# A change to a kernel

A Trainium2 kernel in raw Bass for eight cores. Each change is traced through the code before it is run; then its result is given, and at the end why.

## The inputs

From the reference program:

~~~python
kernel_name = 'mk_recurrent_d1_jaxref_2048_d39b8a'
def setup_inputs(seed: int = 0):
    np.random.seed(seed)
    _w = jnp.asarray
    def _L0_attn_setup():
        import jax, jax.numpy as jnp
        import numpy as np
        B, L, C, K = (4, 1024, 32, 64)
        key = jax.random.key(seed)
        k1, k2, k3, k4, k5 = jax.random.split(key, 5)
        scale = 1.0 / np.sqrt(K)
        return {'x': jax.random.normal(k1, (B, L, C * K), dtype=jnp.float32), 'Wqkv': jax.random.normal(k2, (C, K, 3 * K), dtype=jnp.float32) * scale, 'bqkv': jax.random.normal(k3, (C, 3 * K), dtype=jnp.float32) * 0.02, 'Wout': jax.random.normal(k4, (K, K), dtype=jnp.float32) * scale, 'bout': jax.random.normal(k5, (K,), dtype=jnp.float32) * 0.02}
    _L0_attn_in = _L0_attn_setup()
    def _L0_ffn_setup():
        import jax, jax.numpy as jnp
        import numpy as np
        HIDDEN = 2048
        INTER = 8192
        B, S = (4, 1024)
        def _qmatmul(x, w_int8, scale):
            y = jnp.einsum('bsh,ho->bso', x, w_int8.astype(x.dtype))
            return y * scale
        key = jax.random.key(seed)
        ks = jax.random.split(key, 7)
        x = jax.random.normal(ks[0], (B, S, HIDDEN), dtype=jnp.float32)
        w_gate = jax.random.randint(ks[1], (HIDDEN, INTER), -128, 128, dtype=jnp.int32).astype(jnp.int8)
        w_up = jax.random.randint(ks[2], (HIDDEN, INTER), -128, 128, dtype=jnp.int32).astype(jnp.int8)
        w_down = jax.random.randint(ks[3], (INTER, HIDDEN), -128, 128, dtype=jnp.int32).astype(jnp.int8)
        s_gate = jax.random.uniform(ks[4], (INTER,), dtype=jnp.float32) * 0.02 + 0.001
        s_up = jax.random.uniform(ks[5], (INTER,), dtype=jnp.float32) * 0.02 + 0.001
        s_down = jax.random.uniform(ks[6], (HIDDEN,), dtype=jnp.float32) * 0.02 + 0.001
        return {'x': x, 'w_gate': w_gate, 'w_up': w_up, 'w_down': w_down, 's_gate': s_gate, 's_up': s_up, 's_down': s_down}
    _L0_ffn_in = _L0_ffn_setup()
    _d = {
        "L0_attn_x": _L0_attn_in["x"],
        "L0_attn_Wqkv": _L0_attn_in["Wqkv"],
        "L0_attn_bqkv": _L0_attn_in["bqkv"],
        "L0_attn_Wout": _L0_attn_in["Wout"],
        "L0_attn_bout": _L0_attn_in["bout"],
        "L0_ffn_w_gate": _L0_ffn_in["w_gate"],
        "L0_ffn_w_up": _L0_ffn_in["w_up"],
        "L0_ffn_w_down": _L0_ffn_in["w_down"],
        "L0_ffn_s_gate": _L0_ffn_in["s_gate"],
        "L0_ffn_s_up": _L0_ffn_in["s_up"],
        "L0_ffn_s_down": _L0_ffn_in["s_down"],
    }
    _x0 = _d["L0_attn_x"]
    _d["L0_attn_x"] = jax.random.normal(jax.random.fold_in(jax.random.key(seed), 1), (4, 4096, 2048), dtype=_x0.dtype)
    del _x0
    return _d
~~~

## The kernel

This version passes the check below. Parts that the changes do not touch are left out, as marked.

~~~python
import numpy as np
import concourse.bass as bass
import concourse.mybir as mybir
from concourse.bass_utils import run_bass_kernel_spmd
from contextlib import ExitStack
F32 = mybir.dt.float32
BF16 = mybir.dt.bfloat16
I8 = mybir.dt.int8
AF = mybir.ActivationFunctionType
ALU = mybir.AluOpType
N_CORES = 8
D = 2048
CH = 16
NE = 32
M = 64
J = 16
NTOK = 2048
TT = 512
NTT = NTOK // TT
NS = NTOK // 64
NG = NS * 8
NU = M * NTT
NB = NTT * 4 * 4 * 4
EPS = 1e-5
def host_pack(inputs):
# ... lines 26 to 59 left out
    sd_col = np.ascontiguousarray(sd.reshape(J, 128).T)
    return x, dict(wqkv_pk=wqkv_pk, bqkv_col=bqkv_col, wout_pk=wout_pk, bout_col=bout_col,
                   wgu_pk=wgu_pk, wd_pk=wd_pk, sg_col=sg_col, su_col=su_col, sd_col=sd_col)
MF = 12
UNITS = ([(m, tt, tt * MF + m) for tt in range(NTT) for m in range(MF)]
         + [(m, tt, 3 * MF + m) for m in range(MF, M - 2) for tt in range(NTT)]
         + [(m, tt, 3 * MF + m) for tt in range(NTT) for m in (M - 2, M - 1)])
LOADS = {ld: m for m, tt, ld in UNITS}
NLD = len(LOADS)
LAST_OF_LD = {ld: u for u, (m, tt, ld) in enumerate(UNITS)}
U0 = 4
NSLOT = NU + NB // 2
SLOW = 12
RATE = 1.399
Q_SLOT = 28
def by_dve(x):
    return x % 8 in (1, 3, 4, 5, 7)
def dve_chunks(x):
    return len([1 for i in range(x) if by_dve(i)])
def ln_slot(ti):
    return 2 + 2 * (ti - 4)
def slot_of(t):
    return U0 + 2 * t if t < SLOW else U0 + 2 * SLOW + int((t - SLOW) * RATE)
GROUPS_AT = [[] for _ in range(NSLOT + 1)]
for _t in range(NG + 5):
    GROUPS_AT[slot_of(_t)].append(_t)
def build_program():
    nc = bass.Bass("TRN2", target_bir_lowering=False)
    x_tm = nc.dram_tensor("x_tm", [NTOK, D], F32, kind="ExternalInput").ap()
    x_fm = nc.dram_tensor("x_fm", [D, NTOK], F32, kind="ExternalInput").ap()
    wqkv_in = nc.dram_tensor("wqkv_pk", [128, 48 * 128], F32, kind="ExternalInput").ap()
    bqkv_in = nc.dram_tensor("bqkv_col", [128, 48], F32, kind="ExternalInput").ap()
    wout_in = nc.dram_tensor("wout_pk", [128, 64], F32, kind="ExternalInput").ap()
    bout_in = nc.dram_tensor("bout_col", [128, 1], F32, kind="ExternalInput").ap()
    wgu_in = nc.dram_tensor("wgu_pk", [M, 128, 2 * CH * 128], I8, kind="ExternalInput").ap()
    wd_in = nc.dram_tensor("wd_pk", [J, 128, M * 128], I8, kind="ExternalInput").ap()
    sg_in = nc.dram_tensor("sg_col", [128, M], F32, kind="ExternalInput").ap()
    su_in = nc.dram_tensor("su_col", [128, M], F32, kind="ExternalInput").ap()
    sd_in = nc.dram_tensor("sd_col", [128, J], F32, kind="ExternalInput").ap()
    y_fm = nc.dram_tensor("y_fm", [D, NTOK], F32, kind="ExternalOutput").ap()
    fuse_d = nc.dram_tensor("fuse_d", [NTT, 128, M * TT], BF16, kind="Internal").ap()
    qkv_d = nc.dram_tensor("qkv_d", [NS, 128, 64 * 64], BF16, kind="Internal").ap()
    s_d = nc.dram_tensor("s_d", [NS, 128, J * 64], BF16, kind="Internal").ap()
    with ExitStack() as ctx:
        def sb(name, shape, dt):
            return ctx.enter_context(nc.sbuf_tensor(name, shape, dt))
        def sem(name):
            return ctx.enter_context(nc.semaphore(name))
        xn = sb("xn", [128, CH * NTOK], BF16)
        wring = sb("wring", [128, 2 * 4096], BF16)
        E_b = sb("E_b", [128, 6 * 4096], BF16)
        zl1 = sb("zl1", [128, 2048], BF16)
# ... lines 112 to 116 left out
        sig = sb("sig", [128, 3 * TT], BF16)
        gs = sb("gs", [128, 4 * TT], BF16)
        us = sb("us", [128, 3 * TT], BF16)
        wqkv_b = sb("wqkv_b", [128, 48 * 128], BF16)
        wout_b = sb("wout_b", [128, 64], BF16)
        ident = sb("ident", [128, 128], BF16)
        s_stage = sb("s_stage", [128, 2 * J * 64], BF16)
        fin = sb("fin", [128, 4096], F32)
        xnb1 = sb("xnb1", [128, D], BF16)
        lnz = sb("lnz", [128, 2 * 128], F32)
        rz = sb("rz", [128, 2 * 128], BF16)
# ... lines 128 to 139 left out
        lnv = sb("lnv", [128, 2], F32)
        rstd = sb("rstd", [128, 2], F32)
        nb = sb("nb", [128, 2], F32)
        pb = [ctx.enter_context(nc.psum_tensor(f"pb{i}", [128, 512], F32)) for i in range(8)]
        e_f32 = E_b[:].bitcast(F32)
        fin_bf = fin[:].bitcast(BF16)
        xt = ([e_f32[:, i * 2048:(i + 1) * 2048] for i in range(4)]
              + [fin[:, (i % 2) * 2048:(i % 2 + 1) * 2048] for i in range(12)])
        xnb = [qkv[:, i * 2048:(i + 1) * 2048] for i in range(4)] + [xnb1[:, :]] * 12
        def stage(f):
            if f < 12:
                return E_b[:, f * 2048:(f + 1) * 2048]
            return fin_bf[:, (f % 4) * 2048:(f % 4 + 1) * 2048]
        xfin = [fin[:, i * 512:(i + 1) * 512] for i in range(4)]
        sfin = [fin_bf[:, 4096 + i * 2048:4096 + (i + 1) * 2048] for i in range(2)]
        d_small = sem("d_small")
        d_wqkv = [sem(f"d_wqkv{i}") for i in range(3)]
        d_wout = sem("d_wout")
        d_x = [sem(f"d_x{i}") for i in range(6)]
        d_w = [sem(f"d_w{i}") for i in range(2)]
        d_wd = [sem(f"d_wd{i}") for i in range(4)]
        d_fst = [sem(f"d_fst{i}") for i in range(4)]
        d_sp0 = sem("d_spf")
        d_sp = [sem(f"d_sp{i}") for i in range(4)]
        d_acc = [sem(f"d_acc{i}") for i in range(6)]
        d_sub = [sem(f"d_sub{i}") for i in range(2)]
        d_s = [sem(f"d_s{i}") for i in range(2)]
        d_fq = [sem(f"d_fq{i}") for i in range(4)]
        d_sfin = [sem(f"d_sfin{i}") for i in range(2)]
        d_xfin = [sem(f"d_xfin{i}") for i in range(4)]
        d_y = [sem(f"d_y{i}") for i in range(4)]
        g_ident = sem("g_ident")
        a_ln = sem("a_ln")
        a_xt = sem("a_xt")
        a_q = sem("a_q")
        a_ffn = sem("a_ffn")
        a_exp = sem("a_exp")
        a_rz = sem("a_rz")
        a_s = sem("a_s")
        a_dn = sem("a_dn")
        v_const = sem("v_const")
        v_bn = sem("v_bn")
        v_xt = sem("v_xt")
        v_q = sem("v_q")
        v_max = sem("v_max")
        v_S = sem("v_S")
        v_msub = sem("v_msub")
        v_l1 = sem("v_l1")
        v_l2 = sem("v_l2")
        v_l3 = sem("v_l3")
        v_u = sem("v_u")
        v_uE = sem("v_uE")
        v_fuse = sem("v_fuse")
        v_fa = sem("v_fa")
        v_fin = sem("v_fin")
        p_t = sem("p_t")
        p_q = sem("p_q")
        p_ffn = sem("p_ffn")
        p_z = sem("p_z")
        p_ctx = sem("p_ctx")
        p_wd = sem("p_wd")
        def j_of(n):
            return n % 16
        def x_sem(ti):
            return d_x[ti] if ti < 4 else d_x[4 + ti % 2]
        def spills_before(f):
            return 16 * (6 * (f // 12 - 1) + (0, 4, 5)[f % 12 // 4])
        def x_count(ti):
            return 16 if ti < 4 else 16 * ((ti - 4) // 2 + 1)
        def t_bank(ti, f):
            return pb[(4 * ti + f) % 8] if ti < 4 else pb[7]
        def t_fill(u):
            return [(ti, f) for ti in range(4, 16) for f in range(4) if ln_slot(ti) + 2 + f // 2 == u]
        def gs_out(n):
            if n < 48:
                return gs[:, (n % 3) * TT:(n % 3 + 1) * TT]
            return wqkv_b[:, (n % 12) * TT:(n % 12 + 1) * TT]
        def sync_engine(e):
            for dst, src in ((bias_c, bqkv_in), (bout_c, bout_in), (sg_c, sg_in), (su_c, su_in), (sd_c, sd_in)):
                e.dma_start(out=dst[:], in_=src).then_inc(d_small, 16)
            def spill(sp):
                tt, f = sp // 12, sp % 12
                done = d_sp0 if tt == 0 else d_sp[sp % 4]
                e.wait_ge(a_q, 4 * (sp + 1) - dve_chunks(min(4 * (sp + 1), 48)))
                if tt == 0:
                    e.wait_ge(v_q, dve_chunks(4 * (sp + 1)))
                dst = qkv_d[tt * 8:(tt + 1) * 8].rearrange("s p f -> p s f")
                src = stage(sp).rearrange("p (s f) -> p s f", s=8)
                if f < 4:
                    for h in (0, 1):
                        for r in (0, 1):
                            o = (16 * h + 4 * f) * 64
                            e.dma_start(out=dst[64 * r:64 * r + 64, :, o:o + 256],
                                        in_=src[64 * h:64 * h + 64]).then_inc(done, 16)
                else:
                    o = (f + 4) * 256
                    e.dma_start(out=dst[:, :, o:o + 256], in_=src).then_inc(done, 16)
            def load_sub(s):
                tt = s // 8
                if s >= 2:
                    e.wait_ge(v_u, 8 * (s - 1))
                if tt == 0:
                    e.wait_ge(d_sp0, 16 * 24)
                else:
                    for i in range(4):
                        e.wait_ge(d_sp[i], 16 * 6 * tt)
                e.dma_start(out=qkv[:, (s % 2) * 4096:(s % 2 + 1) * 4096], in_=qkv_d[s]).then_inc(d_sub[s % 2], 16)
            def store_fuse(u):
                m, tt = UNITS[u][:2]
                e.wait_ge(v_fuse, 2 * (u + 1))
                e.dma_start(out=fuse_d[tt, :, m * TT:(m + 1) * TT],
                            in_=gs[:, (u % 4) * TT:(u % 4 + 1) * TT]).then_inc(d_fst[u % 4], 16)
            def store_s(s):
                e.wait_ge(a_s, 2 * (s + 1))
                e.dma_start(out=s_d[s], in_=s_stage[:, (s % 2) * 1024:(s % 2 + 1) * 1024]).then_inc(d_s[s % 2], 16)
            def load_fuse(tt, q):
                if tt == 0:
                    last = max(u for u, (m, t, ld) in enumerate(UNITS) if t == 0 and m // 16 == q)
                    for i in range(4):
                        n = len([u for u in range(last + 1) if u % 4 == i])
                        e.wait_ge(d_fst[i], 16 * n)
                    e.wait_ge(p_ffn, NU - 8 + 2 * (q + 1))
                else:
                    if q == 0 and tt == 1:
                        for i in range(4):
                            e.wait_ge(d_fst[i], 16 * len([u for u in range(NU) if u % 4 == i]))
                    e.wait_ge(p_wd, ((tt - 1) * 4 + 3) * 16 + q * 4 + 4)
                e.dma_start(out=xn[:, q * 8192:(q + 1) * 8192],
                            in_=fuse_d[tt, :, q * 8192:(q + 1) * 8192]).then_inc(d_fq[q], 16)
            def load_sfin(gr):
                tt, jg = gr // 4, gr % 4
                if gr >= 2:
                    e.wait_ge(v_fin, 8 * (gr - 1))
                e.wait_ge(d_s[0], 16 * 4 * (tt + 1))
                e.wait_ge(d_s[1], 16 * 4 * (tt + 1))
                e.dma_start(
                    out=sfin[gr % 2].rearrange("p (s f) -> p s f", s=8),
                    in_=s_d[tt * 8:(tt + 1) * 8, :, jg * 256:(jg + 1) * 256].rearrange("s p f -> p s f"),
                ).then_inc(d_sfin[gr % 2], 16)
            def load_xfin(n):
                tt, j = n // J, j_of(n)
                if n >= 4:
                    e.wait_ge(d_y[n % 4], 16 * (n // 4))
                e.dma_start(out=xfin[n % 4],
                            in_=x_fm[j * 128:(j + 1) * 128, tt * TT:(tt + 1) * TT]).then_inc(d_xfin[n % 4], 16)
            def store_y(n):
                tt, j = n // J, j_of(n)
                e.wait_ge(v_fin, 2 * (n + 1))
                e.dma_start(out=y_fm[j * 128:(j + 1) * 128, tt * TT:(tt + 1) * TT],
                            in_=xfin[n % 4]).then_inc(d_y[n % 4], 16)
            for u in range(NSLOT + 4):
                if u < 3:
                    for sp in range(4 * u, 4 * u + 4):
                        spill(sp)
                if u == 3:
                    load_sub(0)
                    load_sub(1)
                if 2 <= u < NU + 2:
                    store_fuse(u - 2)
                X = 48 + u - 1 - Q_SLOT
                if 48 <= X < 192 and X % 4 == 3:
                    spill(X // 4)
                for s in range(2, NS):
                    if slot_of(8 * (s - 1) + 3) + 1 == u:
                        load_sub(s)
                for s in range(NS):
                    if slot_of(8 * s + 12) + 1 == u:
                        store_s(s)
                for q in range(4):
                    if u == NU - 8 + 2 * q + 2:
                        load_fuse(0, q)
                if u >= NU:
                    b0 = 2 * (u - NU)
                    tt, jg, q = b0 // 64, b0 // 16 % 4, b0 // 4 % 4
                    if jg == 3 and b0 % 4 == 2 and tt < 3:
                        load_fuse(tt + 1, q)
                    gr = b0 // 16
                    if b0 % 16 == 0 and gr < 12:
                        load_sfin(gr)
                    if b0 == 8:
                        for n in range(4):
                            load_xfin(n)
                    if b0 % 16 in (0, 2, 4, 6) and 1 <= gr <= 12:
                        n = 4 * (gr - 1) + b0 % 16 // 2
                        store_y(n)
                        load_xfin(n + 4)
            load_sfin(12)
            load_sfin(13)
            for gr in range(12, 16):
                for n in range(4 * gr, 4 * gr + 4):
                    store_y(n)
                    if n + 4 < 64:
                        load_xfin(n + 4)
                if gr + 2 < 16:
                    load_sfin(gr + 2)
            for i in range(4):
                e.wait_ge(d_y[i], 16 * 16)
        def scalar_engine(e):
            def norm(ti):
                b = ti % 2
                e.activation(lnv[:, b:b + 1], mv[:, 2 * b + 1:2 * b + 2], AF.Ln,
                             bias=eps_c[:, :])._wait_ge(v_bn, 6 * (ti + 1)).then_inc(a_ln, 1)
                e.activation(rstd[:, b:b + 1], lnv[:, b:b + 1], AF.Exp,
                             scale=-0.5)._wait_ge(a_ln, 4 * ti + 1).then_inc(a_ln, 1)
                e.activation(nb[:, b:b + 1], nmean[:, b:b + 1], AF.Identity,
                             scale=rstd[:, b:b + 1])._wait_ge(a_ln, 4 * ti + 2).then_inc(a_ln, 1)
                if ti >= 5:
                    e.wait_ge(p_t, 4 * ti)
                e.activation(xnb[ti], xt[ti], AF.Identity, bias=nb[:, b:b + 1],
                             scale=rstd[:, b:b + 1])._wait_ge(a_ln, 4 * ti + 3).then_inc(a_ln, 1)
            def evict_t(ti, f):
                o = ti // 4 * 8192 + f * 4 * TT
                dst = xn[:, o:o + 4 * TT].rearrange("p (c n) -> p c n", c=4)
                e.activation(dst[:, :, (ti % 4) * 128:(ti % 4 + 1) * 128],
                             t_bank(ti, f)[:, 0:512].rearrange("p (c n) -> p c n", c=4),
                             AF.Copy)._wait_ge(p_t, 4 * ti + f + 1).then_inc(a_xt, 1)
            def evict_q(X):
                x, f = X % 48, X // 4
                if x % 4 == 0 and f >= 16:
                    e.wait_ge(d_sp[f % 4], spills_before(f))
                bank = pb[4 + X % 4] if X < 48 else pb[7]
                dst = stage(f).rearrange("p (s c n) -> p s c n", s=8, c=4)[:, :, x % 4, :]
                e.activation(dst, bank[:, 0:512].rearrange("p (s n) -> p s n", s=8), AF.Identity,
                             bias=bias_c[:, x:x + 1],
                             scale=0.125 if 16 <= x < 32 else 1.0)._wait_ge(p_q, X + 1).then_inc(a_q, 1)
            def evict_unit(u):
                m, b, g, r = UNITS[u][0], u % 2, u % 4, u % 3
                e_b = e32[:, b * TT:(b + 1) * TT]
                gate, up = pb[2 * b][:, 0:TT], pb[2 * b + 1][:, 0:TT]
                e.wait_ge(p_ffn, u + 1)
                o = e.activation(e_b, gate, AF.Relu, bias=lim_c[:, :], scale=sg_c[:, m:m + 1])
                if u >= 2:
                    o._wait_ge(a_ffn, 6 * (u - 1))
                o.then_inc(a_ffn, 1)
                o = e.activation(gs[:, g * TT:(g + 1) * TT], gate, AF.Identity, scale=sg_c[:, m:m + 1])
                if u >= 4:
                    o._wait_ge(d_fst[g], 16 * (u // 4))
                o.then_inc(a_ffn, 1)
                e.activation(e_b, e_b, AF.Exp, bias=lim_c[:, :],
                             scale=-1.0)._wait_ge(a_ffn, 6 * u + 1).then_inc(a_ffn, 1)
                o = e.activation(us[:, r * TT:(r + 1) * TT], up, AF.Identity, scale=su_c[:, m:m + 1])
                if u >= 3:
                    o._wait_ge(v_fuse, 2 * (u - 2))
                o.then_inc(a_ffn, 1)
                e.activation(e_b, e_b, AF.Ln, bias=ones_c[:, :])._wait_ge(a_ffn, 6 * u + 3).then_inc(a_ffn, 1)
                e.activation(sig[:, r * TT:(r + 1) * TT], e_b, AF.Exp,
                             scale=-1.0)._wait_ge(a_ffn, 6 * u + 5).then_inc(a_ffn, 1)
            def evict_down(n):
                j, b = j_of(n), n % 2
                e_b = e32[:, b * TT:(b + 1) * TT]
                bank = pb[n % 4][:, 0:TT]
                e.wait_ge(p_wd, (n // 4) * 16 + 13 + n % 4)
                if n >= 2:
                    e.wait_ge(v_fa, n - 1)
                if n < 3:
                    e.wait_ge(v_fuse, 2 * NU)
                    e.wait_ge(d_fst[n], 16 * len([u for u in range(NU) if u % 4 == n]))
                elif n < 48:
                    e.wait_ge(v_fin, 2 * (n - 2))
                elif n < 60:
                    e.wait_ge(p_q, 192)
                else:
                    e.wait_ge(v_fin, 2 * (n - 11))
                o = e.activation(e_b, bank, AF.Relu, bias=lim_c[:, :], scale=sd_c[:, j:j + 1])
                if n >= 2:
                    o._wait_ge(a_dn, 5 * (n - 1))
                o.then_inc(a_dn, 1)
                e.activation(gs_out(n), bank, AF.Identity, scale=sd_c[:, j:j + 1]).then_inc(a_dn, 1)
                e.activation(e_b, e_b, AF.Exp, bias=lim_c[:, :],
                             scale=-1.0)._wait_ge(a_dn, 5 * n + 1).then_inc(a_dn, 1)
                e.activation(e_b, e_b, AF.Ln, bias=ones_c[:, :])._wait_ge(a_dn, 5 * n + 3).then_inc(a_dn, 1)
                e.activation(sig[:, b * TT:(b + 1) * TT], e_b, AF.Exp,
                             scale=-1.0)._wait_ge(a_dn, 5 * n + 4).then_inc(a_dn, 1)
            def recip(t):
                z = (t % 2) * 128
                e.activation(lnz[:, z:z + 128], pb[6][:, z:z + 128], AF.Ln)._wait_ge(p_z, t + 1).then_inc(a_rz, 1)
                if t >= 2:
                    e.wait_ge(v_u, t - 1)
                e.activation(rz[:, z:z + 128], lnz[:, z:z + 128], AF.Exp,
                             scale=-1.0)._wait_ge(a_rz, 2 * t + 1).then_inc(a_rz, 1)
            def exp_group(t):
                ev = E_b[:, (t % 6) * 4096:(t % 6 + 1) * 4096]
                e.activation(ev, ev, AF.Exp)._wait_ge(v_msub, t + 1).then_inc(a_exp, 1)
            def evict_s(s):
                if s >= 2:
                    e.wait_ge(d_s[s % 2], 16 * (s // 2))
                for h in (0, 1):
                    o = (s % 2) * 1024 + h * 512
                    e.activation(s_stage[:, o:o + 512], pb[4 + h][:, 0:512], AF.Identity,
                                 bias=bout_c[:, :])._wait_ge(p_ctx, 8 * (s + 1)).then_inc(a_s, 1)
            e.wait_ge(v_const, 3)
            norm(0)
# ... lines 432 to 438 left out
            for u in range(NSLOT + 1):
                X = 48 + u - 1 - Q_SLOT
                if 48 <= X < 192:
                    evict_q(X)
                if 1 <= u <= NU:
                    evict_unit(u - 1)
                if u < 3:
# ... lines 446 to 451 left out
                for ti in range(4, 16):
                    if ln_slot(ti) + 1 == u:
                        norm(ti)
                if u > NU:
                    for b in (2 * (u - 1 - NU), 2 * (u - 1 - NU) + 1):
                        if b // 4 % 4 == 3:
                            evict_down(b // 16 * 4 + b % 4)
                for t in GROUPS_AT[u]:
                    if 0 <= t - 2 < NG:
                        recip(t - 2)
                    if t < NG:
                        exp_group(t)
                    if t >= 5 and (t - 5) % 8 == 7:
# ... lines 465 to 468 left out
        def vector_engine(e):
# ... lines 470 to 472 left out
            def stats(ti):
                b = ti % 2
                e.wait_ge(x_sem(ti), x_count(ti))
                if ti >= 2:
                    e.wait_ge(a_ln, 4 * (ti - 1))
                for c in range(4):
                    e.bn_stats(bst[:, b * 24 + c * 6:b * 24 + c * 6 + 6],
                               xt[ti][:, c * 512:(c + 1) * 512]).then_inc(v_bn, 1)
                e.bn_aggr(mv[:, 2 * b:2 * b + 2],
                          bst[:, b * 24:(b + 1) * 24])._wait_ge(v_bn, 6 * ti + 4).then_inc(v_bn, 1)
                e.tensor_scalar_mul(nmean[:, b:b + 1], mv[:, 2 * b:2 * b + 1],
                                    -1.0)._wait_ge(v_bn, 6 * ti + 5).then_inc(v_bn, 1)
            def evict_t(ti, f):
                o = ti // 4 * 8192 + f * 4 * TT
                dst = xn[:, o:o + 4 * TT].rearrange("p (c n) -> p c n", c=4)
                e.tensor_copy(dst[:, :, (ti % 4) * 128:(ti % 4 + 1) * 128],
                              t_bank(ti, f)[:, 0:512].rearrange("p (c n) -> p c n", c=4),
                              )._wait_ge(p_t, 4 * ti + f + 1).then_inc(v_xt, 1)
            def evict_q(x):
                f = x // 4
                dst = stage(f).rearrange("p (s c n) -> p s c n", s=8, c=4)[:, :, x % 4, :]
                src = pb[4 + x % 4][:, 0:512].rearrange("p (s n) -> p s n", s=8)
                if 16 <= x < 32:
                    o = e.tensor_scalar(dst, src, 0.125, bias_c[:, x:x + 1], ALU.mult, ALU.add)
                else:
                    o = e.tensor_scalar(dst, src, bias_c[:, x:x + 1], None, ALU.add)
                o._wait_ge(p_q, x + 1).then_inc(v_q, 1)
            def fuse_gate(u):
                b, g = u % 3, u % 4
                g_v = gs[:, g * TT:(g + 1) * TT]
                e.tensor_tensor(g_v, g_v, sig[:, b * TT:(b + 1) * TT],
                                ALU.mult)._wait_ge(a_ffn, 6 * (u + 1)).then_inc(v_fuse, 1)
            def fuse_up(u):
                b, g = u % 3, u % 4
                g_v = gs[:, g * TT:(g + 1) * TT]
                e.tensor_tensor(g_v, g_v, us[:, b * TT:(b + 1) * TT],
                                ALU.mult)._wait_ge(v_fuse, 2 * u + 1).then_inc(v_fuse, 1)
            def gate_out(n):
                b = n % 2
                e.tensor_tensor(gs_out(n), gs_out(n), sig[:, b * TT:(b + 1) * TT],
                                ALU.mult)._wait_ge(a_dn, 5 * (n + 1)).then_inc(v_fa, 1)
            def final(n):
                gr = n // 4
                s_v = sfin[gr % 2].rearrange("p (s j n) -> p s j n", s=8, j=4)[:, :, n % 4, :]
                e.wait_ge(d_sfin[gr % 2], 16 * (gr // 2 + 1))
                g_3 = gs_out(n).rearrange("p (s n) -> p s n", s=8)
                e.tensor_tensor(g_3, g_3, s_v, ALU.mult)._wait_ge(v_fa, n + 1).then_inc(v_fin, 1)
                e.wait_ge(d_xfin[n % 4], 16 * (n // 4 + 1))
                e.tensor_tensor(xfin[n % 4], gs_out(n), xfin[n % 4],
                                ALU.add)._wait_ge(v_fin, 2 * n + 1).then_inc(v_fin, 1)
            def maxima(s):
                o = (s % 2) * 4096
                w = 13 * s
                k3 = qkv[:, o:o + 2048]
                e.wait_ge(d_sub[s % 2], 16 * (s // 2 + 1))
                if s:
                    e.wait_ge(v_l2, 8 * s - 1)
                    e.wait_ge(v_msub, 8 * s)
                hi, lo = zl1[:, 0:1024], zl1[:, 1024:2048]
                e.tensor_tensor(hi, k3[:, 0:1024], k3[:, 1024:2048], ALU.max).then_inc(v_max, 1)
                e.tensor_tensor(lo, k3[:, 0:1024], k3[:, 1024:2048], ALU.min).then_inc(v_max, 1)
                for i, n in enumerate((512, 256, 128, 64)):
                    e.tensor_tensor(hi[:, 0:n], hi[:, 0:n], hi[:, n:2 * n],
                                    ALU.max)._wait_ge(v_max, w + 2 * i + 1).then_inc(v_max, 1)
                    e.tensor_tensor(lo[:, 0:n], lo[:, 0:n], lo[:, n:2 * n],
                                    ALU.min)._wait_ge(v_max, w + 2 * i + 2).then_inc(v_max, 1)
                q3 = qkv[:, o + 2048:o + 3072].rearrange("p (i n) -> p i n", i=CH)
                hb = hi[:, 0:64].unsqueeze(1).broadcast_to([128, CH, 64])
                lb = lo[:, 0:64].unsqueeze(1).broadcast_to([128, CH, 64])
                m3 = smax[:, :].rearrange("p (i n) -> p i n", i=CH)
                t3 = zl2[:, 0:1024].rearrange("p (i n) -> p i n", i=CH)
                if s:
                    e.wait_ge(v_l3, 8 * s - 1)
                e.tensor_tensor(m3, q3, hb, ALU.mult)._wait_ge(v_max, w + 9).then_inc(v_max, 1)
                e.tensor_tensor(t3, q3, lb, ALU.mult)._wait_ge(v_max, w + 10).then_inc(v_max, 1)
                e.tensor_tensor(m3, m3, t3, ALU.max)._wait_ge(v_max, w + 12).then_inc(v_max, 1)
            def scores(t):
                s, i = t // 8, t % 8
                o = (s % 2) * 4096
                ev = E_b[:, (t % 6) * 4096:(t % 6 + 1) * 4096].rearrange("p (i e n) -> p i e n", i=2, e=NE)
                q4 = qkv[:, o + 2048 + i * 128:o + 2048 + (i + 1) * 128].rearrange(
                    "p (i n) -> p i n", i=2).unsqueeze(2).broadcast_to([128, 2, NE, 64])
                k4 = qkv[:, o:o + 2048].rearrange("p (e n) -> p e n", e=NE).unsqueeze(1).broadcast_to(
                    [128, 2, NE, 64])
                if t >= 6:
                    e.wait_ge(p_ctx, t - 5)
                e.tensor_tensor(ev, q4, k4, ALU.mult).then_inc(v_S, 1)
            def subtract(t):
                s, i = t // 8, t % 8
                ev = E_b[:, (t % 6) * 4096:(t % 6 + 1) * 4096].rearrange("p (i e n) -> p i e n", i=2, e=NE)
                m4 = smax[:, i * 128:(i + 1) * 128].rearrange(
                    "p (i n) -> p i n", i=2).unsqueeze(2).broadcast_to([128, 2, NE, 64])
                if i == 0:
                    e.wait_ge(v_max, 13 * (s + 1))
                e.tensor_tensor(ev, ev, m4, ALU.subtract)._wait_ge(v_S, t + 1).then_inc(v_msub, 1)
            def halve1(t):
                ev = E_b[:, (t % 6) * 4096:(t % 6 + 1) * 4096].rearrange("p (i f) -> p i f", i=2)
                l1 = zl1[:, :].rearrange("p (i f) -> p i f", i=2)
                if t:
                    e.wait_ge(v_l2, t)
                if t % 8 == 7 and t + 1 < NG:
                    e.wait_ge(v_max, 13 * ((t + 1) // 8 + 1))
                e.tensor_tensor(l1, ev[:, :, 0:1024], ev[:, :, 1024:2048],
                                ALU.add)._wait_ge(a_exp, t + 1).then_inc(v_l1, 1)
            def halve2(t):
                l1 = zl1[:, :].rearrange("p (i f) -> p i f", i=2)
                l2 = zl2[:, :].rearrange("p (i f) -> p i f", i=2)
                if t:
                    e.wait_ge(v_l3, t)
                e.tensor_tensor(l2, l1[:, :, 0:512], l1[:, :, 512:1024],
                                ALU.add)._wait_ge(v_l1, t + 1).then_inc(v_l2, 1)
            def halve3(t):
                l2 = zl2[:, :].rearrange("p (i f) -> p i f", i=2)
                l3 = zl3[:, (t % 2) * 512:(t % 2 + 1) * 512].rearrange("p (i f) -> p i f", i=2)
                if t >= 2:
                    e.wait_ge(p_z, t - 1)
                e.tensor_tensor(l3, l2[:, :, 0:256], l2[:, :, 256:512],
                                ALU.add)._wait_ge(v_l2, t + 1).then_inc(v_l3, 1)
            def weight(t):
                s, i = t // 8, t % 8
                o = (s % 2) * 4096 + 3072 + i * 128
                if t:
                    e.wait_ge(v_uE, t)
                e.tensor_tensor(u_b[:, :], qkv[:, o:o + 128], rz[:, (t % 2) * 128:(t % 2 + 1) * 128],
                                ALU.mult)._wait_ge(a_rz, 2 * (t + 1)).then_inc(v_u, 1)
            def weigh(t):
                ev = E_b[:, (t % 6) * 4096:(t % 6 + 1) * 4096].rearrange("p (i e n) -> p i e n", i=2, e=NE)
                u4 = u_b[:, :].rearrange("p (i n) -> p i n", i=2).unsqueeze(2).broadcast_to([128, 2, NE, 64])
                e.tensor_tensor(ev, ev, u4, ALU.mult)._wait_ge(v_u, t + 1).then_inc(v_uE, 1)
# ... lines 602 to 623 left out
            n_fa = 0
            for t in range(NG + 3):
                if t % 8 == 0 and t < NG:
                    maxima(t // 8)
                fused = []
                while n_fuse < NU and n_fuse <= slot_of(t) - 2:
                    fused.append(n_fuse)
                    n_fuse += 1
                if t < NG:
                    scores(t)
                for u in fused[:1]:
                    fuse_gate(u)
                if t < NG:
                    subtract(t)
                for u in fused[:1]:
                    fuse_up(u)
                for u in range(slot_of(t - 1) + 1 if t else U0, slot_of(t) + 1):
                    for ti in range(4, 16):
                        if ln_slot(ti) == u:
                            stats(ti)
                while n_fa < 60 and NU + (n_fa // 4 * 16 + 12 + n_fa % 4) // 2 + 1 <= slot_of(t):
                    gate_out(n_fa)
                    if n_fa < 48:
                        final(n_fa)
                    n_fa += 1
                if 0 <= t - 1 < NG:
                    halve1(t - 1)
                for u in fused[1:]:
                    fuse_gate(u)
                if t >= 3:
                    weight(t - 3)
                if 0 <= t - 1 < NG:
                    halve2(t - 1)
                for u in fused[1:]:
                    fuse_up(u)
                if 0 <= t - 1 < NG:
                    halve3(t - 1)
                if t >= 3:
# ... lines 662 to 668 left out
        def tensor_engine(e):
            def transpose(ti, f):
                if f == 0:
                    e.wait_ge(a_ln, 4 * (ti + 1))
                if ti >= 4:
                    e.wait_ge(a_xt, 8 + 4 * (ti - 4) + f)
                    e.wait_ge(a_q, 48 - dve_chunks(48))
                    e.wait_ge(v_q, dve_chunks(48))
                elif ti >= 2:
                    e.wait_ge((a_xt, v_xt)[f % 2], 2 * (ti - 2) + f // 2 + 1)
                for li in range(4):
                    c = 4 * f + li
                    o = e.matmul(t_bank(ti, f)[:, li * 128:(li + 1) * 128], xnb[ti][:, c * 128:(c + 1) * 128],
                                 ident[:, :], start=True, stop=True)
                o.then_inc(p_t, 1)
            def qkv_chunk(X):
                tt, x = X // 48, X % 48
                if X < 48:
                    bank = pb[4 + x % 4]
                    if x >= 4 and by_dve(x - 4):
                        e.wait_ge(v_q, dve_chunks(x - 3))
                    elif x >= 4:
                        e.wait_ge(a_q, x - 3 - dve_chunks(x - 3))
                else:
                    bank = pb[7]
                    e.wait_ge(a_q, X - dve_chunks(48))
                    e.wait_ge(a_xt, 56)
                c = x % 16
                if X in (16, 32):
                    e.wait_ge(d_wqkv[X // 16], 16)
                e.matmul(bank[:, 0:512], wqkv_b[:, x * 128:(x + 1) * 128],
                         xn[:, tt * 8192 + c * TT:tt * 8192 + (c + 1) * TT],
                         start=True, stop=True).then_inc(p_q, 1)
            def gate_up(u, c):
                m, tt, ld = UNITS[u]
                w = (ld % 2) * 4096
                rv = xn[:, tt * 8192 + c * TT:tt * 8192 + (c + 1) * TT]
                e.matmul(pb[2 * (u % 2)][:, 0:TT], wring[:, w + c * 128:w + (c + 1) * 128], rv,
                         start=(c == 0), stop=(c == CH - 1))
                o = e.matmul(pb[2 * (u % 2) + 1][:, 0:TT], wring[:, w + (CH + c) * 128:w + (CH + c + 1) * 128], rv,
                             start=(c == 0), stop=(c == CH - 1))
                if c == CH - 1:
                    o.then_inc(p_ffn, 1)
            def unit_start(u):
                m, tt, ld = UNITS[u]
                e.wait_ge(d_w[ld % 2], 16 * (ld // 2 + 1))
                if u % MF == 0 and u < NTT * MF:
                    e.wait_ge(a_xt, 8 + 16 * tt)
                    e.wait_ge(v_xt, 8)
                if u >= 2:
                    e.wait_ge(a_ffn, 6 * (u - 2) + 4)
            def down_block(b):
                tt, jg, q, jj = b // 64, b // 16 % 4, b // 4 % 4, b % 4
                n = b // 16 * 4 + jj
                if b % 4 == 0 and jg == 0:
                    e.wait_ge(d_fq[q], 16 * (tt + 1))
                if q == 0:
                    if n < 4:
                        e.wait_ge(a_ffn, 6 * NU)
                    else:
                        e.wait_ge(a_dn, 5 * (n - 4) + 2)
                e.wait_ge(d_wd[b % 4], 16 * (b // 4 + 1))
                for mi in range(16):
                    o = e.matmul(pb[jj][:, 0:TT], wring[:, (b % 4) * 2048 + mi * 128:(b % 4) * 2048 + (mi + 1) * 128],
                                 xn[:, q * 8192 + mi * TT:q * 8192 + (mi + 1) * TT],
                                 start=(q == 0 and mi == 0), stop=(q == 3 and mi == 15))
                o.then_inc(p_wd, 1)
            def sums(t):
                e.wait_ge(v_l3, t + 1)
                if t:
                    e.wait_ge(a_rz, 2 * t - 1)
                l3 = zl3[:, (t % 2) * 512:(t % 2 + 1) * 512].rearrange("p (i e n) -> p i e n", i=2, e=4)
                for k in range(4):
                    o = e.matmul(pb[6][:, (t % 2) * 128:(t % 2 + 1) * 128], ident[:, :], l3[:, :, k, :],
                                 start=(k == 0), stop=(k == 3))
                o.then_inc(p_z, 1)
            def project(t):
                s, i = t // 8, t % 8
                e.wait_ge(d_acc[t % 6], 16 * (t // 6 + 1))
                if i == 0 and s:
                    e.wait_ge(a_s, 2 * s)
                c4 = E_b[:, (t % 6) * 4096:(t % 6) * 4096 + 2048].rearrange("p (h j n) -> p h j n", j=16, h=2)
                for g in (0, 1):
                    for h in (0, 1):
                        o = e.matmul(pb[4 + g][64 * h:64 * h + 64, 0:512], wout_b[:, :],
                                     c4[:, h, 8 * g:8 * g + 8, :], start=(i == 0), stop=(i == 7),
                                     tile_position=(0, 64 * h))
                o.then_inc(p_ctx, 1)
            e.wait_ge(g_ident, 2)
            for ti in range(4):
                for f in range(4):
                    transpose(ti, f)
            for u in range(NSLOT):
                if u < NU:
                    unit_start(u)
                    if u == 0:
                        e.wait_ge(d_wqkv[0], 16)
                        e.wait_ge(d_wout, 16)
                    for c in range(CH):
# ... lines 768 to 774 left out
                        if c == 7:
                            for t in GROUPS_AT[u]:
                                if 0 <= t - 5 < NG:
                                    project(t - 5)
                                if 0 <= t - 2 < NG:
                                    sums(t - 2)
                    if 48 <= 48 + u - Q_SLOT < 192:
                        qkv_chunk(48 + u - Q_SLOT)
                else:
                    down_block(2 * (u - NU))
                    for t in GROUPS_AT[u]:
                        if 0 <= t - 5 < NG:
                            project(t - 5)
                        if 0 <= t - 2 < NG:
                            sums(t - 2)
                    down_block(2 * (u - NU) + 1)
        def gpsimd_engine(e):
            def load_x(ti):
                e.dma_start(out=xt[ti], in_=x_tm[ti * 128:(ti + 1) * 128, :]).then_inc(x_sem(ti), 16)
            def load_w(ld):
                if ld >= 2:
                    e.wait_ge(p_ffn, LAST_OF_LD[ld - 2] + 1)
                e.dma_start(out=wring[:, (ld % 2) * 4096:(ld % 2 + 1) * 4096],
                            in_=wgu_in[LOADS[ld]]).then_inc(d_w[ld % 2], 16)
            for ti in range(4):
                load_x(ti)
            e.memset(ident[:, :], 0.0).then_inc(g_ident, 1)
            e.affine_select(ident[:, :], ident[:, :], pattern=[[-1, 128]], compare_op=ALU.not_equal, fill=1.0,
                            base=0, channel_multiplier=1)._wait_ge(g_ident, 1).then_inc(g_ident, 1)
            load_w(0)
            e.dma_start(out=wqkv_b[:, 0:2048], in_=wqkv_in[:, 0:2048]).then_inc(d_wqkv[0], 16)
            e.dma_start(out=wout_b[:, :], in_=wout_in).then_inc(d_wout, 16)
            load_w(1)
            for i in (1, 2):
                e.dma_start(out=wqkv_b[:, i * 2048:(i + 1) * 2048],
                            in_=wqkv_in[:, i * 2048:(i + 1) * 2048]).then_inc(d_wqkv[i], 16)
            load_x(4)
            load_x(5)
            def load_wd(b):
                jg, q, jj = b // 16 % 4, b // 4 % 4, b % 4
                if b < 4:
                    e.wait_ge(p_ffn, LAST_OF_LD[NLD - 2 + b // 2] + 1)
                else:
                    e.wait_ge(p_wd, b - 3)
                e.dma_start(out=wring[:, (b % 4) * 2048:(b % 4 + 1) * 2048],
                            in_=wd_in[jg * 4 + jj][:, q * 2048:(q + 1) * 2048]).then_inc(d_wd[b % 4], 16)
            def add_pair(t):
                b = (t % 6) * 4096
                e.wait_ge(v_uE, t + 1)
                e.dma_start(out=E_b[:, b:b + 2048], in_=E_b[:, b + 2048:b + 4096],
                            accum_op=ALU.add).then_inc(d_acc[t % 6], 16)
            for u in range(1, NSLOT):
                for ld in range(2, NLD):
                    if LAST_OF_LD[ld - 2] + 1 == u:
                        load_w(ld)
                for ti in range(6, 16):
                    if ln_slot(ti - 2) + 2 == u:
                        e.wait_ge(a_ln, 4 * (ti - 1))
                        load_x(ti)
                first = 2 * (u - NU) + 3
                if u == NU:
                    for b in range(3):
                        load_wd(b)
                if u >= NU and first < NB:
                    load_wd(first)
                for t in GROUPS_AT[u - 1]:
                    if 0 <= t - 3 < NG:
                        add_pair(t - 3)
                if u >= NU and first + 1 < NB:
                    load_wd(first + 1)
        block = ctx.enter_context(nc.Block())
        @block.sync
        def _(e):
            sync_engine(e)
        @block.vector
        def _(e):
            vector_engine(e)
        @block.scalar
        def _(e):
            scalar_engine(e)
        @block.tensor
        def _(e):
            tensor_engine(e)
        @block.gpsimd
        def _(e):
            gpsimd_engine(e)
    return nc
def kernel(**inputs):
    x, shared = host_pack(inputs)
    nc = build_program()
    in_maps = []
    for i in range(N_CORES):
        xc = x[i * NTOK:(i + 1) * NTOK]
        m = dict(x_tm=np.ascontiguousarray(xc), x_fm=np.ascontiguousarray(xc.T))
        m.update(shared)
        in_maps.append(m)
    res = run_bass_kernel_spmd(nc, in_maps, core_ids=list(range(N_CORES)))
    outs = [np.ascontiguousarray(np.asarray(res.results[i]["y_fm"]).T) for i in range(N_CORES)]
    return np.concatenate(outs, axis=0).reshape(4, 4096, D).astype(np.float32)
~~~

## The check

Each version is built for the chip and then run in the instruction-level simulator with its race detector on. The run must end, and the outputs must be finite and agree with the reference within bounds. A version can fail by a data race, a semaphore race, a deadlock, NaN or inf, wrong values, a read of memory that it has not written, or a refusal by the build. The simulator fills memory that was never written with NaN and refuses most reads of bytes that still belong to an earlier tile. The race detector takes semaphore waits and drains, with what follows from them, as order. Queue order serves between TensorE's matmuls and transposes, except in the row-tile case below; on another engine it does not order a compute instruction's write after an earlier compute instruction's read, whatever the distance. It also counts as data races, when nothing orders them, two engines on one PSUM bank and 32-partition quadrant, reads included; two matmuls from different row tiles of one tiling mode into one bank and quadrant; and two Pool instructions in which different Q7 cores both read or both write the same 16 partitions, the cores being counted from each operand's start partition. A wait on an engine's compute instruction covers its earlier compute instructions. Most reads of SBUF or PSUM bytes last written under another tensor's name are refused, padding included.

## Change 1, to the kernel above

~~~diff
--- before.py
+++ after.py
@@ -157,7 +157,7 @@
         d_wout = sem("d_wout")
         d_x = [sem(f"d_x{i}") for i in range(6)]
         d_w = [sem(f"d_w{i}") for i in range(2)]
-        d_wd = [sem(f"d_wd{i}") for i in range(4)]
+        d_wd = [sem(f"d_wd{i}") for i in range(5)]
         d_fst = [sem(f"d_fst{i}") for i in range(4)]
         d_sp0 = sem("d_spf")
         d_sp = [sem(f"d_sp{i}") for i in range(4)]
@@ -167,6 +167,7 @@
         d_fq = [sem(f"d_fq{i}") for i in range(4)]
         d_sfin = [sem(f"d_sfin{i}") for i in range(2)]
         d_xfin = [sem(f"d_xfin{i}") for i in range(4)]
+        d_xl = [sem(f"d_xl{i}") for i in range(4)]
         d_y = [sem(f"d_y{i}") for i in range(4)]
         g_ident = sem("g_ident")
         a_ln = sem("a_ln")
@@ -198,6 +199,10 @@
         p_z = sem("p_z")
         p_ctx = sem("p_ctx")
         p_wd = sem("p_wd")
+        def wd_room(b):
+            if b % 5 == 4:
+                return xnb1
+            return wring[:, (b % 5) * 2048:(b % 5 + 1) * 2048]
         def j_of(n):
             return n % 16
         def x_sem(ti):
@@ -213,7 +218,13 @@
         def gs_out(n):
             if n < 48:
                 return gs[:, (n % 3) * TT:(n % 3 + 1) * TT]
-            return wqkv_b[:, (n % 12) * TT:(n % 12 + 1) * TT]
+            if n < 60:
+                return wqkv_b[:, (n % 12) * TT:(n % 12 + 1) * TT]
+            return gs[:, (n % 4) * TT:(n % 4 + 1) * TT]
+        def x_out(n):
+            if n < 48:
+                return xfin[n % 4]
+            return e_f32[:, (n % 16) * TT:(n % 16 + 1) * TT]
         def sync_engine(e):
             for dst, src in ((bias_c, bqkv_in), (bout_c, bout_in), (sg_c, sg_in), (su_c, su_in), (sd_c, sd_in)):
                 e.dma_start(out=dst[:], in_=src).then_inc(d_small, 16)
@@ -278,15 +289,18 @@
                 ).then_inc(d_sfin[gr % 2], 16)
             def load_xfin(n):
                 tt, j = n // J, j_of(n)
-                if n >= 4:
+                if n == 48:
+                    e.wait_ge(p_ctx, NG)
+                elif 4 <= n < 48:
                     e.wait_ge(d_y[n % 4], 16 * (n // 4))
-                e.dma_start(out=xfin[n % 4],
-                            in_=x_fm[j * 128:(j + 1) * 128, tt * TT:(tt + 1) * TT]).then_inc(d_xfin[n % 4], 16)
+                e.dma_start(out=x_out(n),
+                            in_=x_fm[j * 128:(j + 1) * 128, tt * TT:(tt + 1) * TT]).then_inc(
+                                d_xfin[n % 4] if n < 48 else d_xl[n // 4 - 12], 16)
             def store_y(n):
                 tt, j = n // J, j_of(n)
                 e.wait_ge(v_fin, 2 * (n + 1))
                 e.dma_start(out=y_fm[j * 128:(j + 1) * 128, tt * TT:(tt + 1) * TT],
-                            in_=xfin[n % 4]).then_inc(d_y[n % 4], 16)
+                            in_=x_out(n)).then_inc(d_y[n % 4], 16)
             for u in range(NSLOT + 4):
                 if u < 3:
                     for sp in range(4 * u, 4 * u + 4):
@@ -322,14 +336,15 @@
                     if b0 % 16 in (0, 2, 4, 6) and 1 <= gr <= 12:
                         n = 4 * (gr - 1) + b0 % 16 // 2
                         store_y(n)
-                        load_xfin(n + 4)
+                        if n < 44:
+                            load_xfin(n + 4)
             load_sfin(12)
+            for n in range(48, 64):
+                load_xfin(n)
             load_sfin(13)
             for gr in range(12, 16):
                 for n in range(4 * gr, 4 * gr + 4):
                     store_y(n)
-                    if n + 4 < 64:
-                        load_xfin(n + 4)
                 if gr + 2 < 16:
                     load_sfin(gr + 2)
             for i in range(4):
@@ -396,10 +411,10 @@
                     e.wait_ge(d_fst[n], 16 * len([u for u in range(NU) if u % 4 == n]))
                 elif n < 48:
                     e.wait_ge(v_fin, 2 * (n - 2))
-                elif n < 60:
+                elif n == 48:
                     e.wait_ge(p_q, 192)
-                else:
-                    e.wait_ge(v_fin, 2 * (n - 11))
+                elif n == 60:
+                    e.wait_ge(v_fin, 2 * 48)
                 o = e.activation(e_b, bank, AF.Relu, bias=lim_c[:, :], scale=sd_c[:, j:j + 1])
                 if n >= 2:
                     o._wait_ge(a_dn, 5 * (n - 1))
@@ -517,8 +532,11 @@
                 e.wait_ge(d_sfin[gr % 2], 16 * (gr // 2 + 1))
                 g_3 = gs_out(n).rearrange("p (s n) -> p s n", s=8)
                 e.tensor_tensor(g_3, g_3, s_v, ALU.mult)._wait_ge(v_fa, n + 1).then_inc(v_fin, 1)
-                e.wait_ge(d_xfin[n % 4], 16 * (n // 4 + 1))
-                e.tensor_tensor(xfin[n % 4], gs_out(n), xfin[n % 4],
+                if n < 48:
+                    e.wait_ge(d_xfin[n % 4], 16 * (n // 4 + 1))
+                else:
+                    e.wait_ge(d_xl[n // 4 - 12], 64)
+                e.tensor_tensor(x_out(n), gs_out(n), x_out(n),
                                 ALU.add)._wait_ge(v_fin, 2 * n + 1).then_inc(v_fin, 1)
             def maxima(s):
                 o = (s % 2) * 4096
@@ -727,9 +745,10 @@
                         e.wait_ge(a_ffn, 6 * NU)
                     else:
                         e.wait_ge(a_dn, 5 * (n - 4) + 2)
-                e.wait_ge(d_wd[b % 4], 16 * (b // 4 + 1))
+                e.wait_ge(d_wd[b % 5], 16 * (b // 5 + 1))
+                room = wd_room(b)
                 for mi in range(16):
-                    o = e.matmul(pb[jj][:, 0:TT], wring[:, (b % 4) * 2048 + mi * 128:(b % 4) * 2048 + (mi + 1) * 128],
+                    o = e.matmul(pb[jj][:, 0:TT], room[:, mi * 128:(mi + 1) * 128],
                                  xn[:, q * 8192 + mi * TT:q * 8192 + (mi + 1) * TT],
                                  start=(q == 0 and mi == 0), stop=(q == 3 and mi == 15))
                 o.then_inc(p_wd, 1)
@@ -814,10 +833,12 @@
                 jg, q, jj = b // 16 % 4, b // 4 % 4, b % 4
                 if b < 4:
                     e.wait_ge(p_ffn, LAST_OF_LD[NLD - 2 + b // 2] + 1)
+                elif b == 4:
+                    e.wait_ge(p_t, 64)
                 else:
-                    e.wait_ge(p_wd, b - 3)
-                e.dma_start(out=wring[:, (b % 4) * 2048:(b % 4 + 1) * 2048],
-                            in_=wd_in[jg * 4 + jj][:, q * 2048:(q + 1) * 2048]).then_inc(d_wd[b % 4], 16)
+                    e.wait_ge(p_wd, b - 4)
+                e.dma_start(out=wd_room(b)[:, 0:2048],
+                            in_=wd_in[jg * 4 + jj][:, q * 2048:(q + 1) * 2048]).then_inc(d_wd[b % 5], 16)
             def add_pair(t):
                 b = (t % 6) * 4096
                 e.wait_ge(v_uE, t + 1)
@@ -831,9 +852,9 @@
                     if ln_slot(ti - 2) + 2 == u:
                         e.wait_ge(a_ln, 4 * (ti - 1))
                         load_x(ti)
-                first = 2 * (u - NU) + 3
+                first = 2 * (u - NU) + 4
                 if u == NU:
-                    for b in range(3):
+                    for b in range(4):
                         load_wd(b)
                 if u >= NU and first < NB:
                     load_wd(first)
~~~

### Trace

1. The hunks, in order.
 - `d_wd` goes from 4 to 5 semaphores, and four new `d_xl` are added.
 - `wd_room(b)` makes five rooms of 2048 bf16: four in `wring`, and `xnb1` for b%5==4.
 - `gs_out(n)`: n=60..63 move from `wqkv_b` to `gs[n%4]`.
 - `x_out(n)`: n>=48 move from `xfin` (in `fin`) to `e_f32`, which is `E_b`.
 - `load_xfin` and `store_y` use `x_out`. The `d_y` wait is dropped for n>=48, and one `p_ctx` wait is added at n==48.
 - Sync program: loads 48..63 move to just after `load_sfin(12)`.
 - `evict_down`: the `p_q` wait stays only at n==48, and one `v_fin` wait of 96 stands at n==60.
 - `final`: `d_xl` wait of 64 for n>=48.
 - `down_block`, `load_wd` and the Pool loop: modulus 5, waits `b - 4`, `first` one larger, b==4 waits `p_t` 64.

2. Weight rooms, first trips. NU=256, NB=256. `UNITS` gives load numbers 0..47, 48..97, 98 and 99, so NLD=100. Load 98 fills the `wring` half with rooms 0 and 1, load 99 that with rooms 2 and 3. b=0,1 wait `p_ffn` 255 and b=2,3 wait `p_ffn` 256, the last readers of those halves. Each lands in a free room.

3. Is `xnb1` free at b=4? Its writers are ACT `norm(ti)` for ti>=4 and its readers are the transposes. There are 16*4=64 `p_t` increments in all, and `e.wait_ge(p_t, 64)` needs every one. PE waited `a_ln` 4*(ti+1) before each tile, so the ACT writes are covered too. `xnb1` is [128, 2048] bf16, exactly one room. The Pool DMA casts int8 to bf16, which the Trainium skill's DMA page allows on that path. The matmul reads it under its own name.

4. Reuse. b=5 takes room 0 and waits `p_wd` 1, so block 0 is done. Middle, b=104: room 104%5=4, waits `p_wd` 100, so block 99, the room's former user, is done. Last, b=255: room 0, waits `p_wd` 251, block 250. `down_block` waits `d_wd[b%5]` for 16*(b//5+1). b=9 is issued only after block 4 finished, and block 4 had waited 16, so no two increments of one `d_wd` are in flight together. The counts close.

5. Could the Pool loop stall or skip? At u=256 it issues 0..3, then first=4, then 5, which waits `p_wd` 1. At u=256+k it issues 2k+4 (waiting `p_wd` 2k), the adds, then 2k+5 (waiting `p_wd` 2k+1). In the old code the first load of the slot also waited 2k and the second 2k+1, so the add pairs meet the same waits. k=125 issues 254 and 255; beyond that the guards stop. All 256 blocks get loaded once.

6. `gs` rooms for n=60..63. Rooms 0..2 were last used by n=45,46,47. `e.wait_ge(v_fin, 2 * 48)` at n==60 requires the second instruction of `final(47)`, which reads `gs_out(47)`. ACT takes its queue in order, so 61..63 inherit it. Room 3 was last used by unit 255: DVE wrote it, and a `d_fst[3]` store read it. `evict_down(0)` waits `v_fuse` 2*NU, which settles the DVE part. Does ACT ever learn that the store ended?

7. That question follows a chain. Sync, in `load_fuse(1, 0)`, waits all four `d_fst` at their full 16*64. That DMA increments `d_fq[0]`. PE waits `d_fq[0]` 32 before block 64, increments `p_wd`, and ACT waits `p_wd` for n=16 and later. So the store of room 3 is ordered well before n=63.

8. Waits removed from n=49..59 and 61..63. For 49..59 the rooms of `wqkv_b` are 1..11, each used once, and `p_q` 192 was waited at n=48. The `e32` and `sig` buffers are guarded by `v_fa` n-1, which is kept. The wait on `final(48)` to `final(51)` at n=60..63 only guarded reuse of `wqkv_b`, which no longer happens.

9. `x_out` space. n=48..63 give f32 columns 0..8191 of `e_f32`, which is bf16 0..16383: group buffers 0..3 of six, inside the 24576. Who still uses them? For each group t the chain is scores, subtract, exp, halve1, then l3, `p_z`, `a_rz`, weight, weigh, `v_uE`, the accumulating DMA, `d_acc`, project, `p_ctx`. `e.wait_ge(p_ctx, NG)` needs all 256 projects, and projects 250..255 wait the last `d_acc` of each of the six buffers. Early users (`xt`, `stage`) precede the first scores or are left out of what moved. Sync issues 49..63 behind that same wait, so they inherit it.

10. Does that wait deadlock? `project(255)` sits at slot_of(260) = 28 + int(248*1.399) = 374, below 384. There PE is at block 236 (n=56), which needs evictions up to n=52 and gate_outs up to 50. None depends on loads 48..63, since DVE runs `final` only for n<48 inside its group loop. `load_sfin(12)` just ahead already waits `d_s` totals that need the last project. Loads 4..47 are still issued in the loop (n=43 loads 47), so finals 44..47 can finish.

11. The DVE tail that runs finals 48..63 is partly left out. Its `final(48)` waits `d_xl[0]` 64: four loads of 16 each, exactly the group's total, so no partial count meets it. Those loads have no DVE dependency past `v_fin` 88. `load_sfin(13)` waits 96, `load_sfin(14)` waits 104 after `store_y(51)`. ACT's `evict_down(60)` now needs 96 where it needed 98, so any tail order that worked before gets what it needs.

12. `d_y`. Stores 44..63 are no longer spaced by a wait. The only remaining waiter is the last line, 16*16 per semaphore, equal to 16 stores each, so only completion of all meets it. For n<48, the load of 44 waits `d_y[0]` 176, the full count issued to that point. Each `xfin` room has no user after 47, and `sfin` lies in the other half of `fin`.

13. Weighing. `store_y(n)` reads `x_out(n)` after `v_fin` 2*(n+1), and `final` reads the loaded x under the `E_b` name through a bitcast. The riskiest new access is the load of `x_fm` into `E_b` for n=48, closed by `e.wait_ge(p_ctx, NG)`; next is `gs` room 3 at n=63, closed by the `d_fst` waits of `load_fuse(1, 0)`. No fault was met, and the arithmetic is unchanged, so the forecast is a pass, the residue lying in the unseen tail.

Verdict before the run: it passes the check (chance of passing: 88 in 100).

### Result

The version passed the check. It also gave the right result on a Trainium2 chip.

## Why change 1 passed

A near version failed with a semaphore race:

~~~text
SemaphoreRace: DVE (I-5907) waits for semaphore $143 d_xfin0 >= 208, which can be met by SP (I-1240) (incremented it to 208) and also by SP (I-1252) (incremented it to 256): on hardware the wait may pass after either.
~~~

From that version to this one:

~~~diff
--- before.py
+++ after.py
@@ -168,4 +168,5 @@
         d_sfin = [sem(f"d_sfin{i}") for i in range(2)]
         d_xfin = [sem(f"d_xfin{i}") for i in range(4)]
+        d_xl = [sem(f"d_xl{i}") for i in range(4)]
         d_y = [sem(f"d_y{i}") for i in range(4)]
         g_ident = sem("g_ident")
@@ -294,5 +295,6 @@
                     e.wait_ge(d_y[n % 4], 16 * (n // 4))
                 e.dma_start(out=x_out(n),
-                            in_=x_fm[j * 128:(j + 1) * 128, tt * TT:(tt + 1) * TT]).then_inc(d_xfin[n % 4], 16)
+                            in_=x_fm[j * 128:(j + 1) * 128, tt * TT:(tt + 1) * TT]).then_inc(
+                                d_xfin[n % 4] if n < 48 else d_xl[n // 4 - 12], 16)
             def store_y(n):
                 tt, j = n // J, j_of(n)
@@ -531,5 +533,8 @@
                 g_3 = gs_out(n).rearrange("p (s n) -> p s n", s=8)
                 e.tensor_tensor(g_3, g_3, s_v, ALU.mult)._wait_ge(v_fa, n + 1).then_inc(v_fin, 1)
-                e.wait_ge(d_xfin[n % 4], 16 * (n // 4 + 1))
+                if n < 48:
+                    e.wait_ge(d_xfin[n % 4], 16 * (n // 4 + 1))
+                else:
+                    e.wait_ge(d_xl[n // 4 - 12], 64)
                 e.tensor_tensor(x_out(n), gs_out(n), x_out(n),
                                 ALU.add)._wait_ge(v_fin, 2 * n + 1).then_inc(v_fin, 1)
~~~

The easiest place to break was the count on which the last 16 x loads are announced. Loads 48 to 63 drop the `d_y` wait and are issued back to back, so many are in flight at once.

In the near version all of them incremented `d_xfin[n % 4]`. Loads 48, 52, 56 and 60 shared `d_xfin0`, taking it to 208, 224, 240 and 256. `final(48)` waited for 16*(48//4+1) = 208. The message says that 208 can be met by I-1240 (to 208) or by I-1252 (to 256): increments of a later load can fill the count while load 48 is unfinished. The numbers fit loads 48 and 60, which the ids do not name, so that pairing is likely.

Here `d_xl[n // 4 - 12]` gives each group of four loads its own semaphore, and `e.wait_ge(d_xl[n // 4 - 12], 64)` asks for 4*16 = 64, all it ever receives. Only completion of all four meets it.

The rule is in the message and in the DMA page, which measured stale data when two in-flight DMAs shared a semaphore. In the kernel before the change, `e.wait_ge(d_y[n % 4], 16 * (n // 4))` kept one load in flight per `d_xfin`. The new room in `E_b` is closed by `e.wait_ge(p_ctx, NG)`.

The trace in hindsight. The forecast was right. Step 11 decided it: four loads of 16 make "exactly the group's total". Step 13 ranked the `E_b` reuse above that point.

Step 10 is false in "needs evictions up to n=52 and gate_outs up to 50". By block 236, block 227 (n=59) has waited `a_dn` 5*55+2 = 277, so eviction 55, which needs `v_fa` 54, gate_outs 0 to 53. The conclusion stands, since finals from 48 on are not in the group loop.

Step 11 is false in "no DVE dependency past `v_fin` 88". `store_y(47)`, earlier on the sync queue, waits 2*48 = 96.

Step 11 also rested on a left-out DVE tail; the pass settles that doubt and the deadlock question.

To carry over. When a change removes the wait that kept one DMA in flight per semaphore, list every load that can then be in flight on that semaphore and check that each wait counts every one whose increment is ordered neither after the wait nor after the increments that it counts, as a 64 on four loads of 16 does here.
